# A change to a kernel

A Trainium2 kernel in Tile for eight cores. Each change is traced through the code before it is run; then its result is given, and at the end why.

## The inputs

From the reference program:

~~~python
kernel_name = 'mk_adj_ffn_d2_adj_r2_eb4aef'
~~~

The reference program's inputs, by name, type and shape, before any split over the cores:

~~~text
x: bfloat16 [8192, 128]
adj: bfloat16 [8192, 8192]
L0_gnn_W: bfloat16 [128, 128]
L0_ffn_gate_w: bfloat16 [128, 8]
L0_ffn_gate_b: bfloat16 [8]
L0_ffn_W1: bfloat16 [8, 128, 256]
L0_ffn_b1: bfloat16 [8, 256]
L0_ffn_W2: bfloat16 [8, 256, 128]
L0_ffn_b2: bfloat16 [8, 128]
L1_gnn_weight: bfloat16 [256, 128]
L1_gnn_bias: bfloat16 [128]
L1_ffn_Wg: bfloat16 [128, 8]
L1_ffn_bg: bfloat16 [8]
L1_ffn_W1: bfloat16 [8, 128, 256]
L1_ffn_b1: bfloat16 [8, 256]
L1_ffn_W2: bfloat16 [8, 256, 128]
L1_ffn_b2: bfloat16 [8, 128]
~~~

## The kernel

This version passes the check below.

~~~python
import concourse.bass as bass
import concourse.tile as tile
from concourse import mybir
BF = mybir.dt.bfloat16
F32 = mybir.dt.float32
ALU = mybir.AluOpType
ACTF = mybir.ActivationFunctionType
GROUPS = [list(range(8))]
P = 128
NT = 8
NC_ = 8
EPS = 1e-5
def input_shard_spec():
    return {"adj": (("core_a", "core_b", "hbm"), None)}
def kernel(tc, ins, outs):
    nc = tc.nc
    x, adj, out = ins["x"], ins["adj"], outs[0]
    PE, DVE, ACT, POOL = nc.tensor, nc.vector, nc.scalar, nc.gpsimd
    pid = nc.sync.partition_id()
    with (
        tc.sbuf_pool(name="const", bufs=1) as cp,
        tc.sbuf_pool(name="keep", bufs=1) as kp,
        tc.psum_pool(name="acc", bufs=1) as accp,
        tc.psum_pool(name="big", bufs=4) as bigp,
        tc.psum_pool(name="misc", bufs=2) as mp,
        tc.sbuf_pool(name="small", bufs=2) as sp,
    ):
        idf = cp.tile([P, P], F32, name="idf")
        idb = cp.tile([P, P], BF, name="idb")
        POOL.memset(idf[:], 0.0)
        POOL.affine_select(out=idf[:], in_=idf[:], compare_op=ALU.not_equal, fill=1.0,
                           base=0, pattern=[[-1, P]], channel_multiplier=1)
        DVE.tensor_copy(idb[:], idf[:])
        ones1 = cp.tile([1, P], BF, name="ones1")
        DVE.memset(ones1[:], 1.0)
        mhalf = cp.tile([P, 8], F32, name="mhalf")
        POOL.memset(mhalf[:], -0.5)
        econst = cp.tile([P, 32], F32, name="econst")
        POOL.memset(econst[:], 2.718281828459045)
        adjT = kp.tile([P, NT, 32, P], F32, name="adjT")
        adjv = adjT[:].bitcast(BF).rearrange("p i b (m q) -> p i b m q", q=2)
        xown = kp.tile([P, NT, P], BF, name="xown")
        xcur = kp.tile([P, NT, P], F32, name="xcur")
        xs = kp.tile([P, 32, 2, P], BF, name="xs")
        yall = xs[:].rearrange("p (r g) q d -> p r (g q) d", r=NC_)
        ymine = kp.tile([P, NT, P], BF, name="ymine")
        dis = kp.tile([P, NT], F32, name="dis")
        oall = adjT[:, 0, :, :].bitcast(BF).rearrange("p b m -> p (b m)").rearrange(
            "p (r i d) -> p r i d", r=NC_, i=NT)
        omine = ymine
        w0T = cp.tile([P, P], BF, name="w0T")
        w1g = cp.tile([P, 2, P], BF, name="w1g")
        biasg = cp.tile([1, P], BF, name="biasg")
        W1 = [cp.tile([P, 8, 256], BF, name=f"W1_{l}") for l in range(2)]
        W2 = [cp.tile([P, 16, P], BF, name=f"W2_{l}") for l in range(2)]
        GW = [cp.tile([P, 8], BF, name=f"GW_{l}") for l in range(2)]
        GB = [cp.tile([1, 8], BF, name=f"GB_{l}") for l in range(2)]
        B1 = [cp.tile([P, 16], F32, name=f"B1_{l}") for l in range(2)]
        B2 = [cp.tile([8, P], BF, name=f"B2_{l}") for l in range(2)]
        def load_consts():
            nc.scalar.dma_start(out=xown[:].rearrange("p (g q) d -> p g q d", q=2),
                                in_=x[bass.ds(nc.scalar.partition_id() * 1024, 1024), :].rearrange(
                                    "(g p q) d -> p g q d", p=P, q=2))
            raww = sp.tile([P, P], BF, name="raww")
            nc.gpsimd.dma_start(out=raww[:], in_=ins["L0_gnn_W"][:, :])
            pw = mp.tile([P, 512], BF, name="pw", tag="misc")
            PE.transpose(pw[:, 0:P], raww[:], idb[:])
            DVE.tensor_copy(w0T[:], pw[:, 0:P])
            nc.gpsimd.dma_start(out=w1g[:], in_=ins["L1_gnn_weight"].rearrange("(t p) f -> p t f", p=P))
            nc.gpsimd.dma_start(out=biasg[:], in_=ins["L1_gnn_bias"].rearrange("(o f) -> o f", o=1))
            names = [("L0_ffn_gate_w", "L0_ffn_gate_b", "L0_ffn_W1", "L0_ffn_b1", "L0_ffn_W2", "L0_ffn_b2"),
                     ("L1_ffn_Wg", "L1_ffn_bg", "L1_ffn_W1", "L1_ffn_b1", "L1_ffn_W2", "L1_ffn_b2")]
            for l in range(2):
                g, gb, a, b, c, d = names[l]
                nc.gpsimd.dma_start(out=GW[l][:], in_=ins[g][:, :])
                nc.gpsimd.dma_start(out=GB[l][:], in_=ins[gb].rearrange("(o f) -> o f", o=1))
                nc.gpsimd.dma_start(out=W1[l][:], in_=ins[a].rearrange("e d h -> d e h"))
                nc.gpsimd.dma_start(out=W2[l][:], in_=ins[c].rearrange("e (t p) d -> p (e t) d", p=P))
                nc.gpsimd.dma_start(out=B2[l][:], in_=ins[d][:, :])
                rawb = sp.tile([16, P], BF, name="rawb")
                nc.gpsimd.dma_start(out=rawb[:], in_=ins[b].rearrange("e (t p) -> (e t) p", p=P))
                pb = mp.tile([P, 512], BF, name="pb", tag="misc")
                PE.transpose(pb[:, 0:16], rawb[:], idb[0:16, 0:16])
                DVE.tensor_copy(B1[l][:], pb[:, 0:16])
        def ln_stats(src, n, name):
            mv = sp.tile([P, n, 2], F32, name=f"mv_{name}", tag=f"mv{n}")
            for i in range(n):
                st = sp.tile([P, 6], F32, name="bnst")
                DVE.bn_stats(st[:], src[i])
                DVE.bn_aggr(mv[:, i, :], st[:])
            ve = sp.tile([P, n], F32, name=f"ve_{name}", tag=f"ve{n}")
            POOL.tensor_scalar(ve[:], mv[:, :, 1], EPS, None, ALU.add)
            POOL.tensor_tensor(mv[:, :, 1], ve[:], mhalf[:, 0:n], ALU.pow)
            return mv
        acc = accp.tile([P, 2, 512], F32, name="acc0", tag="acc")
        with (
            tc.sbuf_pool(name="stage", bufs=4) as stp,
            tc.sbuf_pool(name="pha", bufs=1) as pa,
        ):
            junk = pa.tile([P, 2048], BF, name="junk")
            dstat = pa.tile([P, 2, NC_, P], F32, name="dstat")
            zeros = junk[:, 0:512]
            DVE.memset(zeros, 0.0)
            for h in range(2):
                PE.matmul(acc[:, h, :], lhsT=junk[:, 0:P], rhs=zeros, start=True, stop=False)
            ccm = tc.collective(replica_groups=GROUPS, shared_outs=[dstat[:]], sems=8)
            cc = ccm.__enter__()
            sems = cc.sems
            adjr = adj.rearrange("(g p q) k -> g q p k", p=P, q=2)
            mv0 = None
            for t in range(NT):
                rs = sp.tile([P, 4], F32, name="rs")
                for c in range(4):
                    st = stp.tile([P, 2048], BF, name="st")
                    nc.sync.dma_start(out=st[:], in_=adjr[t // 2, t % 2][:, c * 2048:(c + 1) * 2048])
                    if t == 0 and c == 1:
                        load_consts()
                        nc.scalar.dma_start(out=xs[:], in_=x.rearrange("(b p q) d -> p b q d", p=P, q=2))
                        mv0 = ln_stats([xown[:, i, :] for i in range(NT)], NT, "x")
                    ACT.activation(junk[:], st[:], ACTF.Copy, accum_out=rs[:, c:c + 1])
                    stf = st[:].bitcast(F32)
                    for b4 in range(2):
                        pt = bigp.tile([P, 4, P], F32, name="pt", tag="big")
                        for j in range(4):
                            k = b4 * 4 + j
                            PE.transpose(pt[:, j, :], stf[:, k * P:(k + 1) * P], idf[:])
                        DVE.tensor_copy(adjT[:, t, c * 8 + b4 * 4:c * 8 + b4 * 4 + 4, :], pt[:])
                deg = sp.tile([P, 1], F32, name="deg")
                DVE.tensor_reduce(deg[:], rs[:], mybir.AxisListType.X, ALU.add)
                POOL.tensor_tensor(dis[:, t:t + 1], deg[:], mhalf[:, 0:1], ALU.pow)
                sc = sp.tile([P, 2], F32, name="sc")
                POOL.tensor_copy(sc[:, 0:1], mv0[:, t, 0:1])
                POOL.tensor_tensor(sc[:, 1:2], mv0[:, t, 1:2], dis[:, t:t + 1], ALU.mult)
                psc = mp.tile([P, 512], F32, name="psc", tag="misc")
                PE.transpose(psc[0:2, 0:P], sc[:], idf[:])
                pb0 = 32 * (t % 4)
                dt = dstat[pb0:pb0 + 2, t // 4, :, :]
                scT = sp.tile([2, P], F32, name="scT")
                DVE.tensor_copy(scT[:], psc[0:2, 0:P])
                inc = cc.remote_dma_broadcast_einops(dt, scT[:], remote_sem=sems[t],
                                                     repeat="R p f -> S p R f")
                cc.wait_inc(sems[t], inc, acquire=[dt])
                pcol = mp.tile([P, 512], F32, name="pcol", tag="misc")
                for r in range(NC_):
                    PE.transpose(pcol[:, 2 * r:2 * r + 2], dt[:, r, :], idf[pb0:pb0 + 2, pb0:pb0 + 2])
                col = sp.tile([P, NC_, 2], F32, name="col")
                DVE.tensor_copy(col[:].rearrange("p r s -> p (r s)"), pcol[:, 0:16])
                g, q = t // 2, t % 2
                for r in range(NC_):
                    xt = xs[:, 4 * r + g, q, :]
                    DVE.tensor_scalar(xt, xt, col[:, r, 0:1], col[:, r, 1:2], ALU.subtract, ALU.mult)
                for j in range(t):
                    for r in range(NC_):
                        b = 4 * r + j // 2
                        PE.matmul(acc[:, t // 4, (t % 4) * P:(t % 4 + 1) * P], lhsT=xs[:, b, j % 2, :],
                                  rhs=adjv[:, t, b, :, j % 2], start=False, stop=False)
                for r in range(NC_):
                    b = 4 * r + g
                    last = t == NT - 1 and r == NC_ - 1
                    n0 = min(t + 1, 4)
                    PE.matmul(acc[:, 0, 0:n0 * P], lhsT=xs[:, b, q, :], rhs=adjv[:, 0:n0, b, :, q],
                              start=False, stop=last)
                    if t >= 4:
                        PE.matmul(acc[:, 1, 0:(t - 3) * P], lhsT=xs[:, b, q, :],
                                  rhs=adjv[:, 4:t + 1, b, :, q], start=False, stop=last)
            ccm.__exit__(None, None, None)
        with (
            tc.sbuf_pool(name="hid", bufs=1) as hp,
            tc.sbuf_pool(name="work", bufs=2) as wk,
        ):
            def ffn(l, half, xnT, dst_cb):
                lg = sp.tile([P, 4, 8], F32, name="lg")
                for i in range(4):
                    pl = mp.tile([P, 512], F32, name="pl", tag="misc")
                    PE.matmul(pl[:, 0:8], lhsT=xnT[:, i * P:(i + 1) * P], rhs=GW[l][:], start=True, stop=False)
                    PE.matmul(pl[:, 0:8], lhsT=ones1[:], rhs=GB[l][:], start=False, stop=True)
                    DVE.tensor_copy(lg[:, i, :], pl[:, 0:8])
                top = sp.tile([P, 4, 8], F32, name="top")
                cw = sp.tile([P, 4, 8], F32, name="cw")
                ex = sp.tile([P, 4, 8], F32, name="ex")
                for i in range(4):
                    DVE.max(top[:, i, :], lg[:, i, :])
                if l == 0:
                    sh = sp.tile([P, 4, 8], F32, name="sh")
                    for i in range(4):
                        DVE.tensor_scalar(sh[:, i, :], lg[:, i, :], top[:, i, 0:1], None, ALU.subtract)
                    POOL.tensor_tensor(ex[:].rearrange("p a b -> p (a b)"), econst[:],
                                       sh[:].rearrange("p a b -> p (a b)"), ALU.pow)
                    ssum = sp.tile([P, 4], F32, name="ssum")
                    DVE.tensor_reduce(ssum[:], ex[:], mybir.AxisListType.X, ALU.add)
                    rsum = sp.tile([P, 4], F32, name="rsum")
                    DVE.reciprocal(rsum[:], ssum[:])
                    for i in range(4):
                        m = sp.tile([P, 8], F32, name="m")
                        DVE.tensor_scalar(m[:], lg[:, i, :], top[:, i, 1:2], rsum[:, i:i + 1], ALU.is_ge, ALU.mult)
                        DVE.tensor_tensor(cw[:, i, :], m[:], ex[:, i, :], ALU.mult)
                else:
                    for i in range(4):
                        DVE.tensor_scalar(cw[:, i, :], lg[:, i, :], top[:, i, 1:2], None, ALU.is_ge)
                for i in range(4):
                    pc = mp.tile([P, 512], F32, name="pc", tag="misc")
                    PE.transpose(pc[0:8, 0:P], cw[:, i, :], idf[:])
                    cwT = sp.tile([8, P], BF, name="cwT")
                    DVE.tensor_copy(cwT[:], pc[0:8, 0:P])
                    pbb = mp.tile([P, 512], F32, name="pbb", tag="misc")
                    PE.matmul(pbb[:, 0:P], lhsT=cwT[:], rhs=B2[l][:], start=True, stop=True)
                    xc = xcur[:, half * 4 + i, :]
                    DVE.tensor_tensor(xc, pbb[:, 0:P], xc, ALU.add)
                hT = hp.tile([P, 16, 512], BF, name="hT")
                for eg in range(2):
                    for e in range(4 * eg, 4 * eg + 4):
                        for hh in range(2):
                            ph = bigp.tile([P, 512], F32, name="ph", tag="big")
                            PE.matmul(ph[:], lhsT=W1[l][:, e, hh * P:(hh + 1) * P], rhs=xnT, start=True, stop=True)
                            ACT.activation(hT[:, 2 * e + hh, :], ph[:], ACTF.Gelu,
                                           bias=B1[l][:, 2 * e + hh:2 * e + hh + 1])
                    for i in range(4):
                        py = bigp.tile([P, 4, P], F32, name="py", tag="big")
                        for e4 in range(4):
                            e = eg * 4 + e4
                            for hh in range(2):
                                PE.matmul(py[:, e4, :], lhsT=hT[:, 2 * e + hh, i * P:(i + 1) * P],
                                          rhs=W2[l][:, 2 * e + hh, :], start=(hh == 0), stop=(hh == 1))
                        ii = half * 4 + i
                        for e4 in range(4):
                            e = eg * 4 + e4
                            dst = xcur[:, ii, :]
                            if dst_cb is not None and e == 7:
                                dst = dst_cb(ii)
                            DVE.scalar_tensor_tensor(dst, py[:, e4, :], cw[:, i, e:e + 1], xcur[:, ii, :],
                                                     ALU.mult, ALU.add)
            def norm_T(half, mv, dst_bf):
                xnT = wk.tile([P, 512], BF, name="xnT")
                pt = mp.tile([P, 512], BF, name="ptn", tag="misc")
                for i in range(4):
                    ii = half * 4 + i
                    DVE.tensor_scalar(dst_bf(i), xcur[:, ii, :], mv[:, i, 0:1], mv[:, i, 1:2],
                                      ALU.subtract, ALU.mult)
                    PE.transpose(pt[:, i * P:(i + 1) * P], dst_bf(i), idb[:])
                DVE.tensor_copy(xnT[:], pt[:])
                return xnT
            y1T = []
            ccm = tc.collective(replica_groups=GROUPS, shared_outs=[xs[:]], sems=2)
            cc = ccm.__enter__()
            sems = cc.sems
            for half in range(2):
                aggT = wk.tile([P, 512], BF, name="aggT")
                ACT.copy(aggT[:], acc[:, half, :])
                po = bigp.tile([P, 4, P], F32, name="po", tag="big")
                for i in range(4):
                    ii = half * 4 + i
                    PE.matmul(po[:, i, :], lhsT=aggT[:, i * P:(i + 1) * P], rhs=w0T[:], start=True, stop=True)
                    DVE.scalar_tensor_tensor(xcur[:, ii, :], po[:, i, :], dis[:, ii:ii + 1], xown[:, ii, :],
                                             ALU.mult, ALU.add)
                mv = ln_stats([xcur[:, half * 4 + i, :] for i in range(4)], 4, f"a{half}")
                xb = wk.tile([P, 4, P], BF, name="xb")
                xnT = norm_T(half, mv, lambda i: xb[:, i, :])
                ffn(0, half, xnT[:], None)
                mv = ln_stats([xcur[:, half * 4 + i, :] for i in range(4)], 4, f"b{half}")
                yT = norm_T(half, mv, lambda i: ymine[:, half * 4 + i, :])
                yTk = kp.tile([P, 512], BF, name=f"yTk{half}")
                DVE.tensor_copy(yTk[:], yT[:])
                y1T.append(yTk)
                inc = cc.remote_dma_broadcast_einops(yall[:, :, half * 4:half * 4 + 4, :],
                                                     ymine[:, half * 4:half * 4 + 4, :],
                                                     remote_sem=sems[half], repeat="R p i d -> S p R i d")
                cc.wait_inc(sems[half], inc, acquire=[yall[:, :, half * 4:half * 4 + 4, :]])
            ccm.__exit__(None, None, None)
            acc1 = accp.tile([P, 2, 512], F32, name="acc1", tag="acc")
            for kh in range(2):
                for h in range(2):
                    for r in range(NC_):
                        for j in range(4 * kh, 4 * kh + 4):
                            b = 4 * r + j // 2
                            PE.matmul(acc1[:, h, :], lhsT=yall[:, r, j, :],
                                      rhs=adjv[:, 4 * h:4 * h + 4, b, :, j % 2],
                                      start=(kh == 0 and r == 0 and j == 0),
                                      stop=(kh == 1 and r == NC_ - 1 and j == 7))
            ccm = tc.collective(replica_groups=GROUPS, shared_outs=[adjT[:, 0, :, :]], sems=2)
            cc = ccm.__enter__()
            sems = cc.sems
            for half in range(2):
                aggT = wk.tile([P, 512], BF, name="aggT")
                ACT.copy(aggT[:], acc1[:, half, :])
                po = bigp.tile([P, 4, P], F32, name="po", tag="big")
                for i in range(4):
                    ii = half * 4 + i
                    PE.matmul(po[:, i, :], lhsT=y1T[half][:, i * P:(i + 1) * P], rhs=w1g[:, 0, :], start=True, stop=False)
                    PE.matmul(po[:, i, :], lhsT=aggT[:, i * P:(i + 1) * P], rhs=w1g[:, 1, :], start=False, stop=False)
                    PE.matmul(po[:, i, :], lhsT=ones1[:], rhs=biasg[:], start=False, stop=True)
                    DVE.scalar_tensor_tensor(xcur[:, ii, :], po[:, i, :], 0.0, xcur[:, ii, :], ALU.max, ALU.add)
                mv = ln_stats([xcur[:, half * 4 + i, :] for i in range(4)], 4, f"c{half}")
                xb = wk.tile([P, 4, P], BF, name="xb")
                xnT = norm_T(half, mv, lambda i: xb[:, i, :])
                ffn(1, half, xnT[:], lambda ii: omine[:, ii, :])
                inc = cc.remote_dma_broadcast_einops(oall[:, :, half * 4:half * 4 + 4, :],
                                                     omine[:, half * 4:half * 4 + 4, :],
                                                     remote_sem=sems[half], repeat="R p i d -> S p R i d")
                cc.wait_inc(sems[half], inc, acquire=[oall[:, :, half * 4:half * 4 + 4, :]])
                ov = out.rearrange("(r g p q) d -> g p r q d", p=P, q=2, g=4)
                for gg in range(2):
                    g = half * 2 + gg
                    nc.sync.dma_start(out=ov[g], in_=oall[:, :, 2 * g:2 * g + 2, :])
            ccm.__exit__(None, None, None)
~~~

## The check

Each version is built for the chip and then run in the instruction-level simulator with its race detector on. The run must end, and the outputs must be finite and agree with the reference within bounds. A version can fail by a data race, a semaphore race, a deadlock, NaN or inf, wrong values, a read of memory that it has not written, or a refusal by the build. The simulator fills memory that was never written with NaN and refuses most reads of bytes that still belong to an earlier tile. Tile gives a tile its slot at its first write; tiles of one tag take their slots in the order in which the code first writes them, while other ready work may be reordered; a deadlock over slots is found when the kernel is built.

## Change 1, to the kernel above

~~~diff
--- before.py
+++ after.py
@@ -8,80 +8,54 @@
 GROUPS = [list(range(8))]
 P = 128
 NT = 8
-NC_ = 8
+NR = 8
 EPS = 1e-5
+AR = 6
+EGROUPS = [(0, 1, 2), (3, 4, 5), (6, 7)]
 def input_shard_spec():
     return {"adj": (("core_a", "core_b", "hbm"), None)}
 def kernel(tc, ins, outs):
     nc = tc.nc
     x, adj, out = ins["x"], ins["adj"], outs[0]
     PE, DVE, ACT, POOL = nc.tensor, nc.vector, nc.scalar, nc.gpsimd
-    pid = nc.sync.partition_id()
     with (
         tc.sbuf_pool(name="const", bufs=1) as cp,
         tc.sbuf_pool(name="keep", bufs=1) as kp,
         tc.psum_pool(name="acc", bufs=1) as accp,
-        tc.psum_pool(name="big", bufs=4) as bigp,
-        tc.psum_pool(name="misc", bufs=2) as mp,
+        tc.psum_pool(name="ph", bufs=3) as php,
+        tc.psum_pool(name="py", bufs=2) as pyp,
+        tc.psum_pool(name="misc", bufs=1) as mp,
         tc.sbuf_pool(name="small", bufs=2) as sp,
     ):
+        adjT = kp.tile([P, NT, 32, P], F32, name="adjT")
+        adjv = adjT[:].bitcast(BF).rearrange("p t b (m q) -> p t b m q", q=2)
+        xown = kp.tile([P, NT, P], BF, name="xown")
+        xcur = kp.tile([P, NT, P], F32, name="xcur")
+        xs = kp.tile([P, NR, NT, P], BF, name="xs")
+        yall = xs
+        ymine = kp.tile([P, NT, P], BF, name="ymine")
+        dis = kp.tile([P, NT], F32, name="dis")
+        oall = adjT[:, 0, :, :].bitcast(BF).rearrange("p b m -> p (b m)").rearrange(
+            "p (r i d) -> p r i d", r=NR, i=NT)
+        omine = ymine
+        r0 = nc.sync.partition_id() * 1024
+        for u in range(4):
+            nc.sync.dma_start(out=xown[32 * u:32 * u + 32].rearrange("m (c q) d -> m c (q d)", q=2),
+                              in_=x[bass.ds(r0 + 256 * u, 256), :].rearrange(
+                                  "(c m q) d -> m c (q d)", m=32, q=2))
         idf = cp.tile([P, P], F32, name="idf")
         idb = cp.tile([P, P], BF, name="idb")
         POOL.memset(idf[:], 0.0)
         POOL.affine_select(out=idf[:], in_=idf[:], compare_op=ALU.not_equal, fill=1.0,
                            base=0, pattern=[[-1, P]], channel_multiplier=1)
-        DVE.tensor_copy(idb[:], idf[:])
-        ones1 = cp.tile([1, P], BF, name="ones1")
-        DVE.memset(ones1[:], 1.0)
         mhalf = cp.tile([P, 8], F32, name="mhalf")
         POOL.memset(mhalf[:], -0.5)
         econst = cp.tile([P, 32], F32, name="econst")
         POOL.memset(econst[:], 2.718281828459045)
-        adjT = kp.tile([P, NT, 32, P], F32, name="adjT")
-        adjv = adjT[:].bitcast(BF).rearrange("p i b (m q) -> p i b m q", q=2)
-        xown = kp.tile([P, NT, P], BF, name="xown")
-        xcur = kp.tile([P, NT, P], F32, name="xcur")
-        xs = kp.tile([P, 32, 2, P], BF, name="xs")
-        yall = xs[:].rearrange("p (r g) q d -> p r (g q) d", r=NC_)
-        ymine = kp.tile([P, NT, P], BF, name="ymine")
-        dis = kp.tile([P, NT], F32, name="dis")
-        oall = adjT[:, 0, :, :].bitcast(BF).rearrange("p b m -> p (b m)").rearrange(
-            "p (r i d) -> p r i d", r=NC_, i=NT)
-        omine = ymine
-        w0T = cp.tile([P, P], BF, name="w0T")
-        w1g = cp.tile([P, 2, P], BF, name="w1g")
-        biasg = cp.tile([1, P], BF, name="biasg")
-        W1 = [cp.tile([P, 8, 256], BF, name=f"W1_{l}") for l in range(2)]
-        W2 = [cp.tile([P, 16, P], BF, name=f"W2_{l}") for l in range(2)]
-        GW = [cp.tile([P, 8], BF, name=f"GW_{l}") for l in range(2)]
-        GB = [cp.tile([1, 8], BF, name=f"GB_{l}") for l in range(2)]
-        B1 = [cp.tile([P, 16], F32, name=f"B1_{l}") for l in range(2)]
-        B2 = [cp.tile([8, P], BF, name=f"B2_{l}") for l in range(2)]
-        def load_consts():
-            nc.scalar.dma_start(out=xown[:].rearrange("p (g q) d -> p g q d", q=2),
-                                in_=x[bass.ds(nc.scalar.partition_id() * 1024, 1024), :].rearrange(
-                                    "(g p q) d -> p g q d", p=P, q=2))
-            raww = sp.tile([P, P], BF, name="raww")
-            nc.gpsimd.dma_start(out=raww[:], in_=ins["L0_gnn_W"][:, :])
-            pw = mp.tile([P, 512], BF, name="pw", tag="misc")
-            PE.transpose(pw[:, 0:P], raww[:], idb[:])
-            DVE.tensor_copy(w0T[:], pw[:, 0:P])
-            nc.gpsimd.dma_start(out=w1g[:], in_=ins["L1_gnn_weight"].rearrange("(t p) f -> p t f", p=P))
-            nc.gpsimd.dma_start(out=biasg[:], in_=ins["L1_gnn_bias"].rearrange("(o f) -> o f", o=1))
-            names = [("L0_ffn_gate_w", "L0_ffn_gate_b", "L0_ffn_W1", "L0_ffn_b1", "L0_ffn_W2", "L0_ffn_b2"),
-                     ("L1_ffn_Wg", "L1_ffn_bg", "L1_ffn_W1", "L1_ffn_b1", "L1_ffn_W2", "L1_ffn_b2")]
-            for l in range(2):
-                g, gb, a, b, c, d = names[l]
-                nc.gpsimd.dma_start(out=GW[l][:], in_=ins[g][:, :])
-                nc.gpsimd.dma_start(out=GB[l][:], in_=ins[gb].rearrange("(o f) -> o f", o=1))
-                nc.gpsimd.dma_start(out=W1[l][:], in_=ins[a].rearrange("e d h -> d e h"))
-                nc.gpsimd.dma_start(out=W2[l][:], in_=ins[c].rearrange("e (t p) d -> p (e t) d", p=P))
-                nc.gpsimd.dma_start(out=B2[l][:], in_=ins[d][:, :])
-                rawb = sp.tile([16, P], BF, name="rawb")
-                nc.gpsimd.dma_start(out=rawb[:], in_=ins[b].rearrange("e (t p) -> (e t) p", p=P))
-                pb = mp.tile([P, 512], BF, name="pb", tag="misc")
-                PE.transpose(pb[:, 0:16], rawb[:], idb[0:16, 0:16])
-                DVE.tensor_copy(B1[l][:], pb[:, 0:16])
+        onec = cp.tile([P, 1], BF, name="onec")
+        DVE.memset(onec[:], 1.0)
+        ones1 = cp.tile([1, P], BF, name="ones1")
+        DVE.memset(ones1[:], 1.0)
         def ln_stats(src, n, name):
             mv = sp.tile([P, n, 2], F32, name=f"mv_{name}", tag=f"mv{n}")
             for i in range(n):
@@ -92,153 +66,221 @@
             POOL.tensor_scalar(ve[:], mv[:, :, 1], EPS, None, ALU.add)
             POOL.tensor_tensor(mv[:, :, 1], ve[:], mhalf[:, 0:n], ALU.pow)
             return mv
+        mv0 = ln_stats([xown[:, i, :] for i in range(NT)], NT, "x")
+        for i in range(NT):
+            DVE.tensor_scalar(ymine[:, i, :], xown[:, i, :], mv0[:, i, 0:1], mv0[:, i, 1:2],
+                              ALU.subtract, ALU.mult)
+        DVE.tensor_copy(idb[:], idf[:])
+        sel = cp.tile([P, 4, 4, 32], F32, name="sel")
+        POOL.memset(sel[:], 0.0)
+        for u in range(4):
+            DVE.tensor_tensor(sel[:, u, u, :], idf[:, 0:32], idf[:, 32:64], ALU.add)
+            DVE.tensor_tensor(sel[:, u, u, :], sel[:, u, u, :], idf[:, 64:96], ALU.add)
+            DVE.tensor_tensor(sel[:, u, u, :], sel[:, u, u, :], idf[:, 96:128], ALU.add)
+        w0T = cp.tile([P, P], BF, name="w0T")
+        w1g = cp.tile([P, 2, P], BF, name="w1g")
+        biasg = cp.tile([1, P], BF, name="biasg")
+        W1 = [cp.tile([P, 8, 256], BF, name=f"W1_{l}") for l in range(2)]
+        W2 = [cp.tile([P, 16, P], BF, name=f"W2_{l}") for l in range(2)]
+        GW = [cp.tile([P, 8], F32, name=f"GW_{l}") for l in range(2)]
+        GB = [cp.tile([P, 8], F32, name=f"GB_{l}") for l in range(2)]
+        B1 = [cp.tile([P, 16], F32, name=f"B1_{l}") for l in range(2)]
+        B2 = [cp.tile([P, P], BF, name=f"B2_{l}") for l in range(2)]
+        names = [("L0_ffn_gate_w", "L0_ffn_gate_b", "L0_ffn_W1", "L0_ffn_b1", "L0_ffn_W2", "L0_ffn_b2"),
+                 ("L1_ffn_Wg", "L1_ffn_bg", "L1_ffn_W1", "L1_ffn_b1", "L1_ffn_W2", "L1_ffn_b2")]
+        def load_small():
+            q = nc.sync
+            raww = cp.tile([P, P], BF, name="raww")
+            q.dma_start(out=raww[:], in_=ins["L0_gnn_W"][:, :])
+            pw = mp.tile([P, P], BF, name="pw", tag="misc")
+            PE.transpose(pw[:, 0:P], raww[:], idb[:])
+            DVE.tensor_copy(w0T[:], pw[:, 0:P])
+            q.dma_start(out=w1g[:], in_=ins["L1_gnn_weight"].rearrange("(t p) f -> p t f", p=P))
+            q.dma_start(out=biasg[:], in_=ins["L1_gnn_bias"].rearrange("(o f) -> o f", o=1))
+            for l in range(2):
+                g, gb, a, b, c, d = names[l]
+                rawg = cp.tile([P, 8], BF, name=f"rawg{l}")
+                q.dma_start(out=rawg[:], in_=ins[g][:, :])
+                DVE.tensor_copy(GW[l][:], rawg[:])
+                rawgb = cp.tile([1, 8], BF, name=f"rawgb{l}")
+                q.dma_start(out=rawgb[:], in_=ins[gb].rearrange("(o f) -> o f", o=1))
+                pg = mp.tile([P, 8], F32, name="pg", tag="misc")
+                PE.matmul(pg[:], lhsT=ones1[:], rhs=rawgb[:], start=True, stop=True)
+                DVE.tensor_copy(GB[l][:], pg[:])
+                for i in range(4):
+                    q.dma_start(out=B2[l][32 * i:32 * i + 8, :], in_=ins[d][:, :])
+                rawb = cp.tile([16, P], BF, name=f"rawb{l}")
+                q.dma_start(out=rawb[:], in_=ins[b].rearrange("e (t p) -> (e t) p", p=P))
+                pb = mp.tile([P, 16], BF, name="pb", tag="misc")
+                PE.transpose(pb[:, 0:16], rawb[:], idb[0:16, 0:16])
+                DVE.tensor_copy(B1[l][:], pb[:, 0:16])
+        def load_weights(l):
+            nc.sync.dma_start(out=W1[l][:], in_=ins[names[l][2]].rearrange("e d h -> d e h"))
+            nc.sync.dma_start(out=W2[l][:], in_=ins[names[l][4]].rearrange("e (t p) d -> p (e t) d", p=P))
         acc = accp.tile([P, 2, 512], F32, name="acc0", tag="acc")
         with (
-            tc.sbuf_pool(name="stage", bufs=4) as stp,
+            tc.sbuf_pool(name="stage", bufs=6) as stp,
             tc.sbuf_pool(name="pha", bufs=1) as pa,
         ):
-            junk = pa.tile([P, 2048], BF, name="junk")
-            dstat = pa.tile([P, 2, NC_, P], F32, name="dstat")
-            zeros = junk[:, 0:512]
-            DVE.memset(zeros, 0.0)
+            zeros = pa.tile([P, 512], BF, name="zeros")
+            dstat = pa.tile([NR, NT, P], F32, name="dstat")
+            rsA = pa.tile([P, NT, 4], F32, name="rsA")
+            DVE.memset(zeros[:], 0.0)
             for h in range(2):
-                PE.matmul(acc[:, h, :], lhsT=junk[:, 0:P], rhs=zeros, start=True, stop=False)
-            ccm = tc.collective(replica_groups=GROUPS, shared_outs=[dstat[:]], sems=8)
+                PE.matmul(acc[:, h, :], lhsT=zeros[:, 0:P], rhs=zeros[:], start=True, stop=False)
+            ccm = tc.collective(replica_groups=GROUPS, shared_outs=[dstat[:], xs[:]], sems=9)
             cc = ccm.__enter__()
             sems = cc.sems
-            adjr = adj.rearrange("(g p q) k -> g q p k", p=P, q=2)
-            mv0 = None
-            for t in range(NT):
-                rs = sp.tile([P, 4], F32, name="rs")
-                for c in range(4):
+            inc = cc.remote_dma_broadcast_einops(xs[:], ymine[:], remote_sem=sems[8],
+                                                 repeat="R p t d -> S p R t d")
+            cc.wait_inc(sems[8], inc, acquire=[xs[:]])
+            adjr = adj.rearrange("(u c m q) (r a j) -> c q u a m r j", u=4, c=4, m=32, q=2, r=8, a=4)
+            def head(t):
+                for u in range(4):
                     st = stp.tile([P, 2048], BF, name="st")
-                    nc.sync.dma_start(out=st[:], in_=adjr[t // 2, t % 2][:, c * 2048:(c + 1) * 2048])
-                    if t == 0 and c == 1:
-                        load_consts()
-                        nc.scalar.dma_start(out=xs[:], in_=x.rearrange("(b p q) d -> p b q d", p=P, q=2))
-                        mv0 = ln_stats([xown[:, i, :] for i in range(NT)], NT, "x")
-                    ACT.activation(junk[:], st[:], ACTF.Copy, accum_out=rs[:, c:c + 1])
-                    stf = st[:].bitcast(F32)
-                    for b4 in range(2):
-                        pt = bigp.tile([P, 4, P], F32, name="pt", tag="big")
-                        for j in range(4):
-                            k = b4 * 4 + j
-                            PE.transpose(pt[:, j, :], stf[:, k * P:(k + 1) * P], idf[:])
-                        DVE.tensor_copy(adjT[:, t, c * 8 + b4 * 4:c * 8 + b4 * 4 + 4, :], pt[:])
+                    src = adjr[t // 2, t % 2, u]
+                    for a in range(4):
+                        nc.sync.dma_start(out=st[32 * a:32 * a + 32].rearrange("p (r j) -> p r j", r=8),
+                                          in_=src[a])
+                    DVE.transpose(adjT[:, t, :, 32 * u:32 * u + 32],
+                                  st[:].bitcast(F32).rearrange("p (b k) -> p b k", k=32))
+                    junk = pa.tile([P, AR * 256], BF, name="junk", tag="junk")
+                    ACT.activation(junk[:], st[:, 0:AR * 256], ACTF.Copy, accum_out=rsA[:, t, u:u + 1])
+                pd = mp.tile([P, 1], F32, name="pd", tag="misc")
+                first = True
+                for b in range(4 * AR, 32):
+                    for q in range(2):
+                        PE.matmul(pd[:], lhsT=adjv[:, t, b, :, q], rhs=onec[:], start=first, stop=False)
+                        first = False
+                for u in range(4):
+                    PE.matmul(pd[:], lhsT=sel[:, u].rearrange("p v m -> p (v m)"), rhs=rsA[:, t, u:u + 1],
+                              start=False, stop=(u == 3))
                 deg = sp.tile([P, 1], F32, name="deg")
-                DVE.tensor_reduce(deg[:], rs[:], mybir.AxisListType.X, ALU.add)
+                DVE.tensor_copy(deg[:], pd[:])
                 POOL.tensor_tensor(dis[:, t:t + 1], deg[:], mhalf[:, 0:1], ALU.pow)
-                sc = sp.tile([P, 2], F32, name="sc")
-                POOL.tensor_copy(sc[:, 0:1], mv0[:, t, 0:1])
-                POOL.tensor_tensor(sc[:, 1:2], mv0[:, t, 1:2], dis[:, t:t + 1], ALU.mult)
-                psc = mp.tile([P, 512], F32, name="psc", tag="misc")
-                PE.transpose(psc[0:2, 0:P], sc[:], idf[:])
-                pb0 = 32 * (t % 4)
-                dt = dstat[pb0:pb0 + 2, t // 4, :, :]
-                scT = sp.tile([2, P], F32, name="scT")
-                DVE.tensor_copy(scT[:], psc[0:2, 0:P])
-                inc = cc.remote_dma_broadcast_einops(dt, scT[:], remote_sem=sems[t],
-                                                     repeat="R p f -> S p R f")
+                psc = mp.tile([1, P], F32, name="psc", tag="misc")
+                PE.transpose(psc[:], dis[:, t:t + 1], idf[:])
+                row = sp.tile([1, P], F32, name="row")
+                DVE.tensor_copy(row[:], psc[:])
+                dt = dstat[:, t, :]
+                inc = cc.remote_dma_broadcast_einops(dt, row[:], remote_sem=sems[t], repeat="R p f -> S (R p) f")
                 cc.wait_inc(sems[t], inc, acquire=[dt])
-                pcol = mp.tile([P, 512], F32, name="pcol", tag="misc")
-                for r in range(NC_):
-                    PE.transpose(pcol[:, 2 * r:2 * r + 2], dt[:, r, :], idf[pb0:pb0 + 2, pb0:pb0 + 2])
-                col = sp.tile([P, NC_, 2], F32, name="col")
-                DVE.tensor_copy(col[:].rearrange("p r s -> p (r s)"), pcol[:, 0:16])
-                g, q = t // 2, t % 2
-                for r in range(NC_):
-                    xt = xs[:, 4 * r + g, q, :]
-                    DVE.tensor_scalar(xt, xt, col[:, r, 0:1], col[:, r, 1:2], ALU.subtract, ALU.mult)
+            def tail(t):
                 for j in range(t):
-                    for r in range(NC_):
-                        b = 4 * r + j // 2
-                        PE.matmul(acc[:, t // 4, (t % 4) * P:(t % 4 + 1) * P], lhsT=xs[:, b, j % 2, :],
-                                  rhs=adjv[:, t, b, :, j % 2], start=False, stop=False)
-                for r in range(NC_):
-                    b = 4 * r + g
-                    last = t == NT - 1 and r == NC_ - 1
+                    for r in range(NR):
+                        PE.matmul(acc[:, t // 4, (t % 4) * P:(t % 4 + 1) * P], lhsT=xs[:, r, j, :],
+                                  rhs=adjv[:, t, 4 * r + j // 2, :, j % 2], start=False, stop=False)
+                pcol = mp.tile([P, NR], F32, name="pcol", tag="misc")
+                PE.transpose(pcol[:], dstat[:, t, :], idf[0:NR, 0:NR])
+                col = sp.tile([P, NR], F32, name="col")
+                DVE.tensor_copy(col[:], pcol[:])
+                DVE.tensor_tensor(xs[:, :, t, :], xs[:, :, t, :],
+                                  col[:].unsqueeze(2).broadcast_to([P, NR, P]), ALU.mult)
+                for r in range(NR):
+                    b = 4 * r + t // 2
+                    last = t == NT - 1 and r == NR - 1
                     n0 = min(t + 1, 4)
-                    PE.matmul(acc[:, 0, 0:n0 * P], lhsT=xs[:, b, q, :], rhs=adjv[:, 0:n0, b, :, q],
+                    PE.matmul(acc[:, 0, 0:n0 * P], lhsT=xs[:, r, t, :], rhs=adjv[:, 0:n0, b, :, t % 2],
                               start=False, stop=last)
                     if t >= 4:
-                        PE.matmul(acc[:, 1, 0:(t - 3) * P], lhsT=xs[:, b, q, :],
-                                  rhs=adjv[:, 4:t + 1, b, :, q], start=False, stop=last)
+                        PE.matmul(acc[:, 1, 0:(t - 3) * P], lhsT=xs[:, r, t, :],
+                                  rhs=adjv[:, 4:t + 1, b, :, t % 2], start=False, stop=last)
+            for t in range(NT):
+                head(t)
+                if t == 1:
+                    load_small()
+                if t >= 1:
+                    tail(t - 1)
+            for l in range(2):
+                load_weights(l)
+            tail(NT - 1)
             ccm.__exit__(None, None, None)
         with (
-            tc.sbuf_pool(name="hid", bufs=1) as hp,
+            tc.sbuf_pool(name="hid", bufs=9) as hp,
             tc.sbuf_pool(name="work", bufs=2) as wk,
         ):
-            def ffn(l, half, xnT, dst_cb):
+            def normed(half, name):
+                return ln_stats([xcur[:, half * 4 + i, :] for i in range(4)], 4, f"{name}{half}")
+            def ffn_in(half, mv):
+                pt = php.tile([P, 4, P], F32, name="ptn", tag="ph")
+                for i in range(4):
+                    xf = wk.tile([P, P], F32, name="xf")
+                    DVE.tensor_scalar(xf[:], xcur[:, half * 4 + i, :], mv[:, i, 0:1], mv[:, i, 1:2],
+                                      ALU.subtract, ALU.mult)
+                    PE.transpose(pt[:, i, :], xf[:], idf[:])
+                xb = wk.tile([P, 512], BF, name="xnT")
+                xf4 = wk.tile([P, 4, P], F32, name="xfT")
+                DVE.tensor_copy(xb[:], pt[:].rearrange("p a b -> p (a b)"))
+                ACT.copy(xf4[:], pt[:])
+                return xb, xf4
+            def bc(ap):
+                return ap.unsqueeze(2).broadcast_to([P, 4, 8])
+            def route(l, half, xf4):
+                pl = mp.tile([P, 4, 8], F32, name="pl", tag="misc")
+                for i in range(4):
+                    PE.matmul(pl[:, i, :], lhsT=xf4[:, i, :], rhs=GW[l][:], start=True, stop=True)
                 lg = sp.tile([P, 4, 8], F32, name="lg")
-                for i in range(4):
-                    pl = mp.tile([P, 512], F32, name="pl", tag="misc")
-                    PE.matmul(pl[:, 0:8], lhsT=xnT[:, i * P:(i + 1) * P], rhs=GW[l][:], start=True, stop=False)
-                    PE.matmul(pl[:, 0:8], lhsT=ones1[:], rhs=GB[l][:], start=False, stop=True)
-                    DVE.tensor_copy(lg[:, i, :], pl[:, 0:8])
+                DVE.tensor_tensor(lg[:], pl[:], GB[l][:].unsqueeze(1).broadcast_to([P, 4, 8]), ALU.add)
                 top = sp.tile([P, 4, 8], F32, name="top")
-                cw = sp.tile([P, 4, 8], F32, name="cw")
-                ex = sp.tile([P, 4, 8], F32, name="ex")
                 for i in range(4):
                     DVE.max(top[:, i, :], lg[:, i, :])
+                cw = sp.tile([P, 4, 32], F32, name="cw")
+                POOL.memset(cw[:], 0.0)
                 if l == 0:
                     sh = sp.tile([P, 4, 8], F32, name="sh")
-                    for i in range(4):
-                        DVE.tensor_scalar(sh[:, i, :], lg[:, i, :], top[:, i, 0:1], None, ALU.subtract)
+                    ex = sp.tile([P, 4, 8], F32, name="ex")
+                    DVE.tensor_tensor(sh[:], lg[:], bc(top[:, :, 0]), ALU.subtract)
                     POOL.tensor_tensor(ex[:].rearrange("p a b -> p (a b)"), econst[:],
                                        sh[:].rearrange("p a b -> p (a b)"), ALU.pow)
+                    m = sp.tile([P, 4, 8], F32, name="m")
+                    DVE.tensor_tensor(m[:], lg[:], bc(top[:, :, 1]), ALU.is_ge)
                     ssum = sp.tile([P, 4], F32, name="ssum")
                     DVE.tensor_reduce(ssum[:], ex[:], mybir.AxisListType.X, ALU.add)
                     rsum = sp.tile([P, 4], F32, name="rsum")
                     DVE.reciprocal(rsum[:], ssum[:])
-                    for i in range(4):
-                        m = sp.tile([P, 8], F32, name="m")
-                        DVE.tensor_scalar(m[:], lg[:, i, :], top[:, i, 1:2], rsum[:, i:i + 1], ALU.is_ge, ALU.mult)
-                        DVE.tensor_tensor(cw[:, i, :], m[:], ex[:, i, :], ALU.mult)
+                    DVE.tensor_tensor(m[:], m[:], bc(rsum[:]), ALU.mult)
+                    DVE.tensor_tensor(cw[:, :, 0:8], m[:], ex[:], ALU.mult)
                 else:
-                    for i in range(4):
-                        DVE.tensor_scalar(cw[:, i, :], lg[:, i, :], top[:, i, 1:2], None, ALU.is_ge)
-                for i in range(4):
-                    pc = mp.tile([P, 512], F32, name="pc", tag="misc")
-                    PE.transpose(pc[0:8, 0:P], cw[:, i, :], idf[:])
-                    cwT = sp.tile([8, P], BF, name="cwT")
-                    DVE.tensor_copy(cwT[:], pc[0:8, 0:P])
-                    pbb = mp.tile([P, 512], F32, name="pbb", tag="misc")
-                    PE.matmul(pbb[:, 0:P], lhsT=cwT[:], rhs=B2[l][:], start=True, stop=True)
-                    xc = xcur[:, half * 4 + i, :]
-                    DVE.tensor_tensor(xc, pbb[:, 0:P], xc, ALU.add)
-                hT = hp.tile([P, 16, 512], BF, name="hT")
-                for eg in range(2):
-                    for e in range(4 * eg, 4 * eg + 4):
+                    DVE.tensor_tensor(cw[:, :, 0:8], lg[:], bc(top[:, :, 1]), ALU.is_ge)
+                pc = mp.tile([P, P], F32, name="pc", tag="misc")
+                PE.transpose(pc[:], cw[:].rearrange("p a b -> p (a b)"), idf[:])
+                cwT = sp.tile([P, P], BF, name="cwT")
+                DVE.tensor_copy(cwT[:], pc[:])
+                return cw, cwT
+            def mm1(l, e, xb):
+                h = hp.tile([P, 2, 512], BF, name="hT")
+                for hh in range(2):
+                    ph = php.tile([P, 512], F32, name="ph", tag="ph")
+                    PE.matmul(ph[:], lhsT=W1[l][:, e, hh * P:(hh + 1) * P], rhs=xb[:], start=True, stop=True)
+                    ACT.activation(h[:, hh, :], ph[:], ACTF.Gelu, bias=B1[l][:, 2 * e + hh:2 * e + hh + 1])
+                return h
+            def mm2(l, half, eg, hs, cw, cwT, dst_cb):
+                for i in range(4):
+                    py = pyp.tile([P, 4, P], F32, name="py", tag="py")
+                    ii = half * 4 + i
+                    es = EGROUPS[eg]
+                    for n, e in enumerate(es):
                         for hh in range(2):
-                            ph = bigp.tile([P, 512], F32, name="ph", tag="big")
-                            PE.matmul(ph[:], lhsT=W1[l][:, e, hh * P:(hh + 1) * P], rhs=xnT, start=True, stop=True)
-                            ACT.activation(hT[:, 2 * e + hh, :], ph[:], ACTF.Gelu,
-                                           bias=B1[l][:, 2 * e + hh:2 * e + hh + 1])
-                    for i in range(4):
-                        py = bigp.tile([P, 4, P], F32, name="py", tag="big")
-                        for e4 in range(4):
-                            e = eg * 4 + e4
-                            for hh in range(2):
-                                PE.matmul(py[:, e4, :], lhsT=hT[:, 2 * e + hh, i * P:(i + 1) * P],
-                                          rhs=W2[l][:, 2 * e + hh, :], start=(hh == 0), stop=(hh == 1))
-                        ii = half * 4 + i
-                        for e4 in range(4):
-                            e = eg * 4 + e4
-                            dst = xcur[:, ii, :]
-                            if dst_cb is not None and e == 7:
-                                dst = dst_cb(ii)
-                            DVE.scalar_tensor_tensor(dst, py[:, e4, :], cw[:, i, e:e + 1], xcur[:, ii, :],
-                                                     ALU.mult, ALU.add)
-            def norm_T(half, mv, dst_bf):
-                xnT = wk.tile([P, 512], BF, name="xnT")
-                pt = mp.tile([P, 512], BF, name="ptn", tag="misc")
-                for i in range(4):
-                    ii = half * 4 + i
-                    DVE.tensor_scalar(dst_bf(i), xcur[:, ii, :], mv[:, i, 0:1], mv[:, i, 1:2],
-                                      ALU.subtract, ALU.mult)
-                    PE.transpose(pt[:, i * P:(i + 1) * P], dst_bf(i), idb[:])
-                DVE.tensor_copy(xnT[:], pt[:])
-                return xnT
+                            PE.matmul(py[:, n, :], lhsT=hs[e][:, hh, i * P:(i + 1) * P],
+                                      rhs=W2[l][:, 2 * e + hh, :], start=(hh == 0), stop=(hh == 1))
+                    if eg == 0:
+                        PE.matmul(py[:, 3, :], lhsT=cwT[32 * i:32 * i + 8, :], rhs=B2[l][32 * i:32 * i + 8, :],
+                                  start=True, stop=True)
+                        DVE.tensor_tensor(xcur[:, ii, :], py[:, 3, :], xcur[:, ii, :], ALU.add)
+                    for n, e in enumerate(es):
+                        dst = xcur[:, ii, :]
+                        if dst_cb is not None and e == 7:
+                            dst = dst_cb(ii)
+                        DVE.scalar_tensor_tensor(dst, py[:, n, :], cw[:, i, e:e + 1], xcur[:, ii, :],
+                                                 ALU.mult, ALU.add)
+            def ffn(l, half, xb, xf4, dst_cb):
+                cw, cwT = route(l, half, xf4)
+                hs = {}
+                for e in range(8):
+                    hs[e] = mm1(l, e, xb)
+                    for eg in range(3):
+                        if e == min(EGROUPS[eg][-1] + 1, 7):
+                            mm2(l, half, eg, hs, cw, cwT, dst_cb)
             y1T = []
             ccm = tc.collective(replica_groups=GROUPS, shared_outs=[xs[:]], sems=2)
             cc = ccm.__enter__()
@@ -246,59 +288,65 @@
             for half in range(2):
                 aggT = wk.tile([P, 512], BF, name="aggT")
                 ACT.copy(aggT[:], acc[:, half, :])
-                po = bigp.tile([P, 4, P], F32, name="po", tag="big")
+                po = pyp.tile([P, 4, P], F32, name="po", tag="py")
                 for i in range(4):
                     ii = half * 4 + i
                     PE.matmul(po[:, i, :], lhsT=aggT[:, i * P:(i + 1) * P], rhs=w0T[:], start=True, stop=True)
                     DVE.scalar_tensor_tensor(xcur[:, ii, :], po[:, i, :], dis[:, ii:ii + 1], xown[:, ii, :],
                                              ALU.mult, ALU.add)
-                mv = ln_stats([xcur[:, half * 4 + i, :] for i in range(4)], 4, f"a{half}")
-                xb = wk.tile([P, 4, P], BF, name="xb")
-                xnT = norm_T(half, mv, lambda i: xb[:, i, :])
-                ffn(0, half, xnT[:], None)
-                mv = ln_stats([xcur[:, half * 4 + i, :] for i in range(4)], 4, f"b{half}")
-                yT = norm_T(half, mv, lambda i: ymine[:, half * 4 + i, :])
-                yTk = kp.tile([P, 512], BF, name=f"yTk{half}")
-                DVE.tensor_copy(yTk[:], yT[:])
-                y1T.append(yTk)
+                xb, xf4 = ffn_in(half, normed(half, "a"))
+                ffn(0, half, xb, xf4, None)
+                mv = normed(half, "b")
+                pt = mp.tile([P, 512], BF, name="pty", tag="misc")
+                for i in range(4):
+                    ii = half * 4 + i
+                    DVE.tensor_scalar(ymine[:, ii, :], xcur[:, ii, :], mv[:, i, 0:1], mv[:, i, 1:2],
+                                      ALU.subtract, ALU.mult)
                 inc = cc.remote_dma_broadcast_einops(yall[:, :, half * 4:half * 4 + 4, :],
                                                      ymine[:, half * 4:half * 4 + 4, :],
                                                      remote_sem=sems[half], repeat="R p i d -> S p R i d")
                 cc.wait_inc(sems[half], inc, acquire=[yall[:, :, half * 4:half * 4 + 4, :]])
+                for i in range(4):
+                    PE.transpose(pt[:, i * P:(i + 1) * P], ymine[:, half * 4 + i, :], idb[:])
+                yTk = kp.tile([P, 512], BF, name=f"yTk{half}")
+                DVE.tensor_copy(yTk[:], pt[:])
+                y1T.append(yTk)
             ccm.__exit__(None, None, None)
             acc1 = accp.tile([P, 2, 512], F32, name="acc1", tag="acc")
-            for kh in range(2):
-                for h in range(2):
-                    for r in range(NC_):
-                        for j in range(4 * kh, 4 * kh + 4):
-                            b = 4 * r + j // 2
-                            PE.matmul(acc1[:, h, :], lhsT=yall[:, r, j, :],
-                                      rhs=adjv[:, 4 * h:4 * h + 4, b, :, j % 2],
-                                      start=(kh == 0 and r == 0 and j == 0),
-                                      stop=(kh == 1 and r == NC_ - 1 and j == 7))
+            def gnn1(kh, h):
+                for r in range(NR):
+                    for j in range(4 * kh, 4 * kh + 4):
+                        PE.matmul(acc1[:, h, :], lhsT=yall[:, r, j, :],
+                                  rhs=adjv[:, 4 * h:4 * h + 4, 4 * r + j // 2, :, j % 2],
+                                  start=(kh == 0 and r == 0 and j == 0),
+                                  stop=(kh == 1 and r == NR - 1 and j == 7))
+            gnn1(0, 0)
+            gnn1(0, 1)
+            gnn1(1, 0)
+            gnn1(1, 1)
             ccm = tc.collective(replica_groups=GROUPS, shared_outs=[adjT[:, 0, :, :]], sems=2)
             cc = ccm.__enter__()
             sems = cc.sems
+            ov = out.rearrange("(r u c m q) d -> c u m r (q d)", r=NR, u=4, c=4, m=32, q=2)
             for half in range(2):
                 aggT = wk.tile([P, 512], BF, name="aggT")
                 ACT.copy(aggT[:], acc1[:, half, :])
-                po = bigp.tile([P, 4, P], F32, name="po", tag="big")
+                po = pyp.tile([P, 4, P], F32, name="po", tag="py")
                 for i in range(4):
                     ii = half * 4 + i
                     PE.matmul(po[:, i, :], lhsT=y1T[half][:, i * P:(i + 1) * P], rhs=w1g[:, 0, :], start=True, stop=False)
                     PE.matmul(po[:, i, :], lhsT=aggT[:, i * P:(i + 1) * P], rhs=w1g[:, 1, :], start=False, stop=False)
                     PE.matmul(po[:, i, :], lhsT=ones1[:], rhs=biasg[:], start=False, stop=True)
                     DVE.scalar_tensor_tensor(xcur[:, ii, :], po[:, i, :], 0.0, xcur[:, ii, :], ALU.max, ALU.add)
-                mv = ln_stats([xcur[:, half * 4 + i, :] for i in range(4)], 4, f"c{half}")
-                xb = wk.tile([P, 4, P], BF, name="xb")
-                xnT = norm_T(half, mv, lambda i: xb[:, i, :])
-                ffn(1, half, xnT[:], lambda ii: omine[:, ii, :])
+                xb, xf4 = ffn_in(half, normed(half, "c"))
+                ffn(1, half, xb, xf4, lambda ii: omine[:, ii, :])
                 inc = cc.remote_dma_broadcast_einops(oall[:, :, half * 4:half * 4 + 4, :],
                                                      omine[:, half * 4:half * 4 + 4, :],
                                                      remote_sem=sems[half], repeat="R p i d -> S p R i d")
                 cc.wait_inc(sems[half], inc, acquire=[oall[:, :, half * 4:half * 4 + 4, :]])
-                ov = out.rearrange("(r g p q) d -> g p r q d", p=P, q=2, g=4)
-                for gg in range(2):
-                    g = half * 2 + gg
-                    nc.sync.dma_start(out=ov[g], in_=oall[:, :, 2 * g:2 * g + 2, :])
+                for c in range(2 * half, 2 * half + 2):
+                    for u in range(4):
+                        nc.sync.dma_start(
+                            out=ov[c, u],
+                            in_=oall[32 * u:32 * u + 32, :, 2 * c:2 * c + 2, :].rearrange("m r q d -> m r (q d)"))
             ccm.__exit__(None, None, None)
~~~

### Trace

1. The diff in order.
- Constants: `NC_` becomes `NR`; `AR = 6` and `EGROUPS` are new.
- PSUM pools: `ph` 3, `py` 2, `misc` 1, `acc` 1.
- `xown` is loaded in four 32-partition pieces with a new row order; `xs` becomes [P,8,8,128].
- `ymine` is normalised up front; `sel`, `onec`, F32 `GW`/`GB` and replicated `B2` are new.
- Loads move to the sync queue.
- `stage` goes to 6 buffers; `dstat` becomes [8,8,128].
- Collective 1 shares `xs` as well and takes 9 semaphores.
- `head` uses `DVE.transpose`, and degrees come from ACT plus PE; `tail` lags by one tile.
- The FFN is split into `route`, `mm1` and `mm2`; `hid` has 9 buffers.
- Output is stored in eight DMAs.

2. PSUM banks. `acc` [P,2,512] F32 is 4 KiB, two banks. With 3 + 2 + 1 the total is 8, exactly all banks. `ptn` and `py` [P,4,P] F32 are 2048 bytes, one bank each.

3. Node order. `xown` puts local row 256u+64c+2m+q on partition 32u+m, tile 2c+q. `st[32a+m, 256r+j]` holds column 1024r+256a+j. As F32 pairs, block b=4r+c', k within the block. The 32×32 transpose puts it at `adjT[32a+k, t, 4r+c', 32u+m]`: column 1024r+256a+64c'+2k+q', which is node partition 32a+k, tile 2c'+q'. `tail` pairs `xs[:, r, j]` with `adjv[:, t, 4*r + j//2, :, j%2]`; they agree. The Trainium skill's VectorE page says the DVE transposes independent 32×32 blocks, which is what this layout wants. The store `(r u c m q)` inverts the same order.

4. Degree. ACT sums `st[:, 0:1536]`, that is r=0..5, into `rsA[32a+m, t, u]`. PE adds b=24..31, r=6 and 7, with `onec`. `sel[p,u,u,m]` is 1 where p%32==m, so the last four matmuls add the sum over a to row 32u+m. The first matmul has start, u=3 has stop; 16+4 matmuls go to one column. All 8192 columns are counted once.

5. Are all (destination, source) pairs summed? t=0: only source 0 into destination 0. t=4: sources 0..3 into destination 4, then source 4 into destinations 0..3 (bank 0) and 4 (bank 1, 128 columns). t=7: source 7 into all eight, with stop at r=7. For `tail(t)`, `head(t)` and the scaling of j<t come earlier in code order. Each pair appears once, and the zero matmuls open both banks.

6. Collective 1. `sems[8]` serves `xs`, `sems[0..7]` serve the `dstat` rows, so no semaphore has two streams. Row R of `dstat[:, t, :]` comes from rank R; `tail` reads eight partitions and transposes with `idf[0:8,0:8]`. Both reads follow `wait_inc` with an acquire of those bytes. Does the later rewrite of `xs` by collective 2 race a peer still reading it? `xs` is declared in its `shared_outs`, and each core's readers precede that entry. The source `ymine` is rewritten only by later tracked DVE writes.

7. `misc` with one slot. The order is `pd`, `psc`, `pw`/`pg`/`pb`, `pcol`, later `pl`, `pc`, `pty`. `pty` is named early but first written after `route` has finished with `pl` and `pc`; each is drained by a DVE instruction before the next first write. No cycle.

8. FFN slots. `mm2` groups fire at e=3, 6 and 7: `min(2+1,7)`, `min(5+1,7)`, `min(7+1,7)`. At e=3, tiles 0..2 exist; at e=7 all eight do, within 9 buffers. `py` columns 0..2 take experts, column 3 takes the bias for eg==0; groups in the bank are closed before the next start, so clearing bits loses nothing. DVE and PE on one bank are kept apart by Tile.

9. The bias matmul takes K=8 at partitions 32i, both operands alike. `cw` is zeroed to 32 columns, so after transposition `cwT[32i+e]` is the weight of expert e for tile i. `B2` has exactly these rows loaded; the unloaded rows are not read. Start 96 is allowed by the tensor engine page. Do two row tiles meet in one bank? Each i has its own `py`, and a `py` on a reused slot waits until the earlier tile on those bytes has had its last use.

10. Operands of the router: `pl` is the only PSUM input of its `tensor_tensor`; F32 `xf4` meets F32 `GW`. POOL touches only SBUF. The FFN result for e==7 goes to `omine` as the last add. The routing arithmetic is unchanged, with less rounding.

11. SBUF bytes per partition, tiles rounded to 32. Const: weights 16384, `sel` 2048, the rest 3904, so 22336. Keep: 131072+16384+4096+2048+2048+32+2048 = 157728. Small: 2×2240 = 4480. Stage 24576; pha 1024+4096+128+3072 = 8320. Everything together is 217440, against 212992 for 208 KiB. Is that a refusal? Of this, `yTk` (2048) and the FFN-only small tags (2×1536) are first written after `stage` and `pha` close. With slots taken at first write, the phase-1 peak is 212320, which fits by 672 bytes. Phase 2 needs `hid` 18432 and `work` 2×(512+1024+2048+1024) = 9216, together below stage plus pha. If outer pools were reserved whole, it would not fit; the stated first-write rule favours the fit, narrowly.

12. Weighing. Layout, sums, slots and semaphores close. The riskiest new access is the early remote write of `xs`, closed by `cc.wait_inc(sems[8], inc, acquire=[xs[:]])`. The remaining doubt is the tight SBUF total, which could turn into a refusal by the build. The forecast is a pass with that reservation.

Verdict before the run: it passes the check (chance of passing: 64 in 100).

### Result

The version was refused by the build.

~~~text
ValueError: Not enough space for pool "pha" with 8.125 kb per partition, max_allocated=0 in MemoryType.SB. There was 3.625 kb per partition left
Pool allocated at kernel.py:143
~~~

## Trying a fix

Step 11 counted 217440 bytes with the outer pools reserved whole. The message confirms that reading: "pha" needs 8.125 kb, 8320 bytes, against 3.625 kb, 3712, so 4608 are missing. `bufs=6` on "stage" set it off: five buffers free 4096, too few; four free 8192.

~~~diff
--- before.py
+++ after.py
@@ -120,5 +120,5 @@
         acc = accp.tile([P, 2, 512], F32, name="acc0", tag="acc")
         with (
-            tc.sbuf_pool(name="stage", bufs=6) as stp,
+            tc.sbuf_pool(name="stage", bufs=4) as stp,
             tc.sbuf_pool(name="pha", bufs=1) as pa,
         ):
~~~

With four `st` buffers 3712 + 8192 = 11904 bytes are left for the 8320 of "pha". After both close, 28288 bytes are free, and "hid" with 18432 and "work" with 9216 need 27648, so 640 remain. Each `st` is released by its transpose and activation, so four slots bring no cycle. A second fault in the new layout or collectives, hidden so far by the refusal, is the main risk. Chance of passing: 68 in 100.

The patched version passed the check.

The run confirms that "pha" fits with four `st` buffers and that no second fault stood behind the refusal in the check; the patched version was not run on a chip. The patch cures the fault and adds no order beyond what four slots bring. It gives up the change's deeper staging, six tiles ahead. `xcur`, idle in phase 1, could hold `junk` and leave room for a fifth buffer; that was not tested.

## Why change 1 failed

The deciding rule comes from the refusal and the sum of the open pools: a pool is placed whole, with every tag it will ever hold, `yTk` and the FFN tags included. The Trainium skill's SBUF page gives about 208 KiB per partition. Before the change, `stage` with four buffers took 16384 and its phase pool 12288, together 28672; the change asked for 32896, which is 4224 more. The rest of the 4608 missing comes from outside these two pools: `const` grew by 2976 bytes, `sel` alone being 2048, while `small` shrank by 256, and the earlier version had only 2336 bytes to spare against the space that the message implies.

On a chip. The build refuses this version, so no program exists and nothing reaches a chip.

The trace in hindsight. Step 11 went wrong. Its total of 217440 agrees with a recount of the printed tiles, but it then subtracted `yTk` (2048) and the "FFN-only small tags (2×1536)" because they "are first written after `stage` and `pha` close", and called the result a fit by 672 bytes.

It assumed that the first-write rule, which says when a tile gets a slot inside its pool, also decides how large a pool is. The printed code nests the scopes: `keep` and `small` stay open around `stage` and `pha`, with fixed `bufs` and tags, so their full sizes stand together. 217440 already exceeds 212992 by 4448. The message gives 4608 missing: the pools open before `pha` sum to 209120, and with the 3712 left that makes 212832, which is 160 bytes below 208 KiB. Nothing printed shows where those 160 bytes go, and the result does not turn on them. The step named that reading and chose the other.

Step 12 carried the error into the forecast. Step 11's sizes for phase 2, 18432 and 9216, hold: the patched version was built with them. Step 1 has one miscount that does not bear on the result: the loops over `half`, `c` and `u` store the output in sixteen DMAs, eight per half, not in eight.

To carry over. When a change deepens any pool or adds tiles to one, outer or nested, add up all pools open at each point at full size, every tag times `bufs`, including tags written only in a later phase. First-write timing of slots does not shrink an open pool.
